# A change to a kernel

A Trainium2 kernel in raw Bass. Each change is traced through the code before it is run; then its result is given, and at the end why.

## The inputs

From the reference program:

~~~python
kernel_name = 'mk_gnn_resnorm_d1_gnn_r32_f2cac2'
_drawn_inputs = setup_inputs
def setup_inputs(seed: int=0):
    np.random.seed(seed)
    _w = jnp.asarray
    def _rec_inputs():
        import jax
        import jax.numpy as jnp
        _gk = jax.random.key(seed)
        x = -0.000202 + 1 * jax.random.normal(jax.random.fold_in(_gk, 1), (50000, 256), jnp.float32)
        src = jax.random.randint(jax.random.fold_in(_gk, 2), (50000,), 0, 50000, jnp.int32)
        dst = jnp.minimum((50000 * jax.random.uniform(jax.random.fold_in(_gk, 3), (50000,)) ** 2.0).astype(jnp.int32), 49999)
        _o = jnp.argsort(dst, stable=True)
        src = src[_o]
        dst = dst[_o]
        edge_attr_64 = -5.3897e-05 + 0.999841 * jax.random.normal(jax.random.fold_in(_gk, 12), (50000, 64), jnp.float32)
        edge_weight1 = jax.random.uniform(jax.random.fold_in(_gk, 13), (50000, 1), jnp.float32, 0.0, 0.999998)
        return (x, src, dst, edge_attr_64, edge_weight1)
    x, src, dst, edge_attr_64, edge_weight1 = _rec_inputs()
    def _L0_gnn_setup():
        import jax, jax.numpy as jnp
        import numpy as np
        LOG2 = float(np.log(2.0))
        def ssp(x):
            return jax.nn.softplus(x) - LOG2
        N_ATOMS, N_EDGES, N_HF, N_RBF = (25000, 12500, 256, 64)
        key = jax.random.key(seed)
        ks = jax.random.split(key, 16)
        s = 1.0 / np.sqrt(N_HF)
        sr = 1.0 / np.sqrt(N_RBF)
        return {'x': jax.random.normal(ks[0], (N_ATOMS, N_HF), jnp.float32), 'rbf': jax.random.normal(ks[1], (N_EDGES, N_RBF), jnp.float32), 'dist_cut': jax.random.uniform(ks[2], (N_EDGES, 1), jnp.float32), 'idx_i': jax.random.randint(ks[3], (N_EDGES,), 0, N_ATOMS), 'idx_j': jax.random.randint(ks[4], (N_EDGES,), 0, N_ATOMS), 'W_in2f': jax.random.normal(ks[5], (N_HF, N_HF), jnp.float32) * s, 'Wf1': jax.random.normal(ks[6], (N_RBF, N_HF), jnp.float32) * sr, 'bf1': jnp.zeros((N_HF,), jnp.float32), 'Wf2': jax.random.normal(ks[7], (N_HF, N_HF), jnp.float32) * s, 'bf2': jnp.zeros((N_HF,), jnp.float32), 'Wo1': jax.random.normal(ks[8], (N_HF, N_HF), jnp.float32) * s, 'bo1': jnp.zeros((N_HF,), jnp.float32), 'Wo2': jax.random.normal(ks[9], (N_HF, N_HF), jnp.float32) * s, 'bo2': jnp.zeros((N_HF,), jnp.float32)}
    _L0_gnn_all = _L0_gnn_setup()
    _L0_gnn_in = {k: v for k, v in _L0_gnn_all.items() if k in ('W_in2f', 'Wf1', 'bf1', 'Wf2', 'bf2', 'Wo1', 'bo1', 'Wo2', 'bo2')}
    del _L0_gnn_all
    return {'x': x, 'src': src, 'dst': dst, 'edge_attr_64': edge_attr_64, 'edge_weight1': edge_weight1, 'L0_gnn_W_in2f': _L0_gnn_in['W_in2f'], 'L0_gnn_Wf1': _L0_gnn_in['Wf1'], 'L0_gnn_bf1': _L0_gnn_in['bf1'], 'L0_gnn_Wf2': _L0_gnn_in['Wf2'], 'L0_gnn_bf2': _L0_gnn_in['bf2'], 'L0_gnn_Wo1': _L0_gnn_in['Wo1'], 'L0_gnn_bo1': _L0_gnn_in['bo1'], 'L0_gnn_Wo2': _L0_gnn_in['Wo2'], 'L0_gnn_bo2': _L0_gnn_in['bo2']}
def setup_inputs(seed=0):
    import zlib
    import numpy as np
    out = dict(_drawn_inputs(seed))
    spreads = {'L0_gnn_bf1': (0.0, 0.8),
     'L0_gnn_bf2': (0.0, 0.509),
     'L0_gnn_bo1': (0.0, 0.336),
     'L0_gnn_bo2': (0.0, 0.1)}
    factors = {}
    for name, (base, spread) in spreads.items():
        noise = np.random.default_rng([zlib.crc32(name.encode()), seed]).standard_normal(out[name].shape)
        drawn = base * np.exp(spread * noise) if base else spread * noise
        out[name] = jnp.asarray(drawn.astype(out[name].dtype))
    for name, factor in factors.items():
        out[name] = (out[name] * factor).astype(out[name].dtype)
    return out
~~~

## The kernel

This version passes the check below.

~~~python
from contextlib import ExitStack
import concourse.bass as bass
from concourse import mybir
ALU = mybir.AluOpType
ACT = mybir.ActivationFunctionType
F32 = mybir.dt.float32
F32R = mybir.dt.float32r
I32 = mybir.dt.int32
P = 128
R = 4
RING = 13
XRING = 12
ARING = 2
SRING = 2
AHEAD = 24
EARLY_CLEARS = 8
FIRST_CLEARS = 36
CLEARS_A_STEP = 16
LOG2 = 0.6931471805599453
LN_MAX = 40.0
EPS = 1e-5
class Group:
    def __init__(self, number, parity, nth, rows):
        self.n, self.par, self.nth, self.rows = number, parity, nth, rows
        self.p = rows // R
        self.slot = number % RING
        self.xs = number % XRING
        self.xnth = number // XRING + 1
        self.last = number - RING
def wait(eng, sem, value):
    if isinstance(value, int) and value <= 0:
        return
    eng.wait_ge(sem, value)
def build(nc, t, out):
    N, D = t["x"].shape
    E = N
    G, A = t["edge_attr_64"].shape[:2]
    H = D // P
    ROWS = R * P
    assert D == 2 * P and 2 * A == P and G == -(-E // ROWS) and E % R == 0
    TAIL = E - (G - 1) * ROWS
    def group(n):
        return Group(n, n % 2, n // 2 + 1, ROWS if n < G - 1 else TAIL)
    def run(*stages, before={}):
        for s in range(G + max(lag for _, lag in stages)):
            if s in before:
                before[s]()
            for stage, lag in stages:
                if 0 <= s - lag < G:
                    stage(group(s - lag))
    acc = nc.dram_tensor("acc", [N + R * P, D], F32, kind="Internal").ap()
    with ExitStack() as ctx:
        def sb(name, shape, dt=F32):
            return ctx.enter_context(nc.sbuf_tensor(name, shape, dt))
        def sem(name):
            return ctx.enter_context(nc.semaphore(name))
        pair = [ctx.enter_context(nc.psum_tensor(f"pair{i}", [P, 2, 512], F32)) for i in range(4)]
        bank = [pair[i // 2][:, i % 2] for i in range(8)]
        ident = sb("ident", [P, P])
        later = sb("later", [P, R, P])
        ones_r = sb("ones_r", [P, P], F32R)
        sums = sb("sums", [P, RING, R, D])
        w_in, wf2, wo1 = (sums[:, k // 2, k % 2 * H:(k % 2 + 1) * H] for k in range(3))
        w_in_h, w_in_l, wf2_h, wf2_l, wo1_h, wo1_l = (
            sb(n, [P, H, D], F32R) for n in ("w_in_h", "w_in_l", "wf2_h", "wf2_l", "wo1_h", "wo1_l"))
        wo2_h, wo2_l = w_in_h, w_in_l
        bo1, bo2, wf1, bo2_l = (sums[:, RING - 1, k] for k in range(4))
        bo2_h, ones = sums[:, RING - 2, 0].bitcast(F32R), sums[:, RING - 2, 1, 0:P]
        bo2_l = bo2_l.bitcast(F32R)
        wf1_h = sb("wf1_h", [P, D], F32R)
        wf1_hl = sb("wf1_hl", [P, D], F32R)
        bf1, bf2 = (sb(n, [P, H]) for n in ("bf1", "bf2"))
        neg_bf1 = sb("neg_bf1", [P, H])
        bf1_two = sb("bf1_two", [P, H, 2])
        bias_w = sb("bias_w", [P, H])
        bo2_hl = sb("bo2_hl", [P, D], F32R)
        src_i = sums[:, 2, 0:2].rearrange("p k d -> p (k d)")[:, 0:R * G].bitcast(I32).rearrange("p (r g) -> p r g", r=R)
        src_t, wgt_t = (sb(n, [P, R, G]) for n in ("src_t", "wgt_t"))
        dst_t = sb("dst_t", [P, R, G], I32)
        spare_i = sb("spare_i", [P, 1], I32)
        spare_f = sb("spare_f", [P, R])
        to_spare = sb("to_spare", [P, R, G])
        half = sb("half", [P, 1])
        neg_half = sb("neg_half", [P, R])
        CLEAR = 2
        fill = sb("fill", [P, CLEAR, D])
        attr = sb("attr", [P, ARING, ROWS])
        srcb = sb("srcb", [P, SRING, ROWS], I32)
        xg = sb("xg", [P, XRING, R, D])
        src_ix = [sb(f"src_ix{k}", [P, R], I32) for k in range(RING)]
        x_h, x_l = (sb(n, [P, 2, H, R, P], F32R) for n in ("x_h", "x_l"))
        a_h, a_l = (sb(n, [P, R, P], F32R) for n in ("a_h", "a_l"))
        zs, h_sb = (sb(n, [P, H, 512]) for n in ("zs", "h_sb"))
        ssp_h, ssp_l = (sb(n, [P, 2, H, R, P], F32R) for n in ("ssp_h", "ssp_l"))
        FROM = [0, 4, 7, 9]
        same = sb("same", [P, 2, R * (R + 1) // 2, P], F32R)
        alike = sb("alike", [P, 2, R])
        move = sb("move", [P, R])
        msg_h, msg_l = (sb(n, [P, H, R, P], F32R) for n in ("msg_h", "msg_l"))
        m_h, m_l = (sb(n, [P, R, D], F32R) for n in ("m_h", "m_l"))
        MRING, DEPTH, NRING = 4, 3, 4
        m_in = sums[:, 0:MRING]
        res = sums[:, MRING:MRING + DEPTH]
        normed = sums[:, MRING + DEPTH:MRING + DEPTH + NRING]
        x_in = xg
        grown = [zs, h_sb]
        ssp2 = [sums[:, MRING + DEPTH + NRING + k].rearrange("p r d -> p (r d)").rearrange("p (h n) -> p h n", h=H) for k in range(2)]
        ssp2_h, ssp2_l = ssp_h, ssp_l
        wo2 = attr[:, G % ARING].rearrange("p (h d) -> p h d", h=H)
        squares = srcb[:].rearrange("p u c -> p (u c)").bitcast(F32).rearrange("p (r d) -> p r d", d=D)
        total, neg_mean, square, veps, rstd = (sb(n, [P, DEPTH, R]) for n in ("total", "neg_mean", "square", "veps", "rstd"))
        dve_own = sem("dve_own")
        dst_in, src_in, wgt_in, tab_made = sem("dst_in"), sem("src_in"), sem("wgt_in"), sem("tab_made")
        bo1_in, fill_made, cleared = sem("bo1_in"), sem("fill_made"), sem("cleared")
        made = sem("made")
        bo2_zero, bo2_in = sem("bo2_zero"), sem("bo2_in")
        wf1_in, w_in_in, b_in, wf2_in, wo1_in, wo2_in = (sem(n) for n in ("wf1_in", "w_in_in", "b_in", "wf2_in", "wo1_in", "wo2_in"))
        w_in_cast, wf2_cast, wo1_cast, wo2_cast = (sem(n) for n in ("w_in_cast", "wf2_cast", "wo1_cast", "wo2_cast"))
        wf1_made, w_in_made, wf2_made, wo1_made, wo2_made = (sem(n) for n in ("wf1_made", "w_in_made", "wf2_made", "wo1_made", "wo2_made"))
        two_made, bias_ps, bias_made = sem("two_made"), sem("bias_ps"), sem("bias_made")
        attr_in = [sem(f"attr_in{u}") for u in range(ARING)]
        srcb_in = [sem(f"srcb_in{u}") for u in range(SRING)]
        xg_in = [sem(f"xg_in{u}") for u in range(XRING)]
        added = sem("added")
        src_ready = sem("src_ready")
        same_ready = sem("same_ready")
        move_ready = sem("move_ready")
        xt_ps = sem("xt_ps")
        xh_sb, xl_sb = sem("xh_sb"), sem("xl_sb")
        ah_sb, al_sb = sem("ah_sb"), sem("al_sb")
        z_ps = sem("z_ps")
        abs_sb, exp_sb, ln_sb, ssp_sb, ssph_sb, sspl_sb = (
            sem(n) for n in ("abs_sb", "exp_sb", "ln_sb", "ssp_sb", "ssph_sb", "sspl_sb"))
        h_ps, w_ps = sem("h_ps"), sem("w_ps")
        h_kept = sem("h_kept")
        msg_sb = sem("msg_sb")
        msgh_sb, msgl_sb = sem("msgh_sb"), sem("msgl_sb")
        m_ps = sem("m_ps")
        mh_sb, ml_sb = sem("mh_sb"), sem("ml_sb")
        y_ps, y_sb = sem("y_ps"), sem("y_sb")
        pool_step = sem("pool_step")
        m_got = [sem(f"m_got{u}") for u in range(MRING)]
        x_got = [sem(f"x_got{u}") for u in range(XRING)]
        mt_ps = sem("mt_ps")
        exp2, ln2, ssp2_sb, ssp2h_sb, ssp2l_sb = (sem(n) for n in ("exp2", "ln2", "ssp2_sb", "ssp2h_sb", "ssp2l_sb"))
        o_ps = sem("o_ps")
        res_sb, mean_sb = sem("res_sb"), sem("mean_sb")
        square_sb, square_dve = sem("square_sb"), sem("square_dve")
        veps_sb = sem("veps_sb")
        rstd_sb, norm_sb = sem("rstd_sb"), sem("norm_sb")
        stored = [sem(f"stored{u}") for u in range(NRING)]
        block = ctx.enter_context(nc.Block())
        CLEARS = N // P // CLEAR
        TABLES = 1 + R
        assert N // P % CLEAR == 0
        CLEAR_REST = len(range(CLEARS * CLEAR * P, N + R * P, CLEAR * P))
        def rows_of(ap, g):
            return ap[bass.ds(g.n * ROWS, g.rows)]
        def xg_count(g):
            return sum(16 * R for n in range(g.xs, g.n + 1, XRING))
        def col(table, r, g):
            return table[0:g.p, r, bass.ds(g.n, 1)]
        @block.sync
        def _(sp):
            def load_attr(n):
                g, u = group(n), n % ARING
                wait(sp, al_sb, n - ARING + 1)
                for k in range(2):
                    sp.dma_start(attr[k * A:(k + 1) * A, u], t["edge_attr_64"][n]).then_inc(attr_in[u], 16)
            def load_src(n):
                g, u = group(n), n % SRING
                wait(sp, same_ready, (n - SRING + 1) * R)
                sp.dma_start(srcb[:, u], t["src_rows"][n].partition_broadcast(P)).then_inc(srcb_in[u], 16)
            sp.dma_start(dst_t[:].rearrange("p r g -> p (r g)"), t["dst"].rearrange("p r g -> p (r g)")).then_inc(dst_in, 16)
            load_attr(0)
            sp.dma_start(bo1, t["L0_gnn_bo1"].partition_broadcast(P)).then_inc(bo1_in, 16)
            sp.dma_start(src_i.rearrange("p r g -> p (r g)"), t["src"].rearrange("p r g -> p (r g)")).then_inc(src_in, 16)
            sp.dma_start(wgt_t[:].rearrange("p r g -> p (r g)"), t["edge_weight1"].rearrange("p r g -> p (r g)")).then_inc(wgt_in, 16)
            load_attr(1)
            load_src(0)
            sp.wait_ge(fill_made, 1)
            clears = 0
            def clear_to(count):
                nonlocal clears
                for c in range(clears, min(count, CLEARS)):
                    sp.dma_start(acc[c * CLEAR * P:(c + 1) * CLEAR * P, :].rearrange("(p k) d -> p (k d)", k=CLEAR), fill[:, 0:CLEAR].rearrange("p k d -> p (k d)")).then_inc(cleared, 16)
                clears = max(clears, min(count, CLEARS))
            clear_to(EARLY_CLEARS)
            sp.wait_ge(xg_in[0], 16 * R)
            clear_to(FIRST_CLEARS)
            for a in range(CLEARS * CLEAR * P, N + R * P, CLEAR * P):
                b = min(a + CLEAR * P, N + R * P)
                sp.dma_start(acc[a:b, :].rearrange("(p k) d -> p (k d)", k=CLEAR), fill[0:(b - a) // CLEAR].rearrange("p k d -> p (k d)")).then_inc(cleared, 16)
            for n in range(2, G + 1):
                if n < G:
                    load_attr(n)
                load_src(n - 1)
                clear_to(FIRST_CLEARS + (n - 1) * CLEARS_A_STEP)
            assert clears == CLEARS
            wait(sp, al_sb, G - ARING + 1)
            sp.dma_start(wo2, t["L0_gnn_Wo2"]).then_inc(wo2_in, 16)
            def fetch_m(g):
                if g.n == 0:
                    sp.wait_ge(added, 16 * R * G)
                wait(sp, mt_ps, (g.n - MRING + 1) * H)
                sp.dma_start(m_in[0:g.p, g.n % MRING].rearrange("p r d -> p (r d)"), rows_of(acc, g).rearrange("(p r) d -> p (r d)", r=R)).then_inc(m_got[g.n % MRING], 16)
            def fetch_x(g):
                if g.n < XRING:
                    sp.wait_ge(xt_ps, 2 * max(n + 1 for n in range(G) if n % XRING == g.xs))
                wait(sp, res_sb, g.n - XRING + 1)
                sp.dma_start(x_in[0:g.p, g.xs].rearrange("p r d -> p (r d)"), rows_of(t["x"], g).rearrange("(p r) d -> p (r d)", r=R)).then_inc(x_got[g.xs], 16)
            def store(g):
                u = g.n % NRING
                sp.wait_ge(norm_sb, g.n + 1)
                sp.dma_start(rows_of(out, g).rearrange("(p r) d -> p (r d)", r=R), normed[0:g.p, u].rearrange("p r d -> p (r d)")).then_inc(stored[u], 16)
            for n in range(G - XRING, G):
                fetch_x(group(n % XRING))
            for s in range(G + 8):
                if s < G:
                    fetch_m(group(s))
                if 8 <= s:
                    store(group(s - 8))
                if XRING <= s - 1 < G:
                    fetch_x(group(s - 1))
            for u in range(NRING):
                sp.wait_ge(stored[u], 16 * len(range(u, G, NRING)))
        @block.gpsimd
        def _(pool):
            pool.memset(ident[:], 0.0).then_inc(pool_step, 1)
            pool.memset(later[:], 1.0).then_inc(pool_step, 1)
            pool.memset(neg_half[:], -0.5).then_inc(made, 1)
            pool.memset(half[:], 0.5).then_inc(made, 1)
            pool.memset(ones, 1.0).then_inc(made, 1)
            pool.memset(bo2, 0.0).then_inc(bo2_zero, 1)
            pool.iota(spare_i[:], [[0, 1]], base=N, channel_multiplier=1).then_inc(made, 1)
            pool.wait_ge(pool_step, 2)
            pool.affine_select(out=ident[:], in_=ident[:], compare_op=ALU.not_equal, fill=1.0, base=0,
                               pattern=[[-1, P]], channel_multiplier=1).then_inc(made, 1)
            pool.affine_select(out=later[:, 0], in_=later[:, 0], compare_op=ALU.is_ge, fill=0.0, base=0,
                               pattern=[[1, P]], channel_multiplier=-1).then_inc(made, 1)
            def gather(r):
                def stage(g):
                    if g.n == 0 and r == 0:
                        pool.wait_ge(dst_in, 16)
                    if r == 0:
                        wait(pool, xt_ps, (g.n - XRING + 1) * 2)
                    pool.indirect_dma_start(xg[0:g.p, g.xs, r], None, t["x"],
                                            bass.IndirectOffsetOnAxis(ap=dst_t[0:g.p, r, g.n:g.n + 1], axis=0)).then_inc(xg_in[g.xs], 16)
                return stage
            def scatter(r):
                def stage(g):
                    if r == 0:
                        if g.n == 0:
                            pool.wait_ge(cleared, 16 * (CLEARS + CLEAR_REST))
                        pool.wait_ge(src_ready, g.n + 1)
                        wait(pool, added, g.n * R * 16)
                    if r % 2 == 0:
                        pool.wait_ge(y_sb, g.n * 2 + r // 2 + 1)
                    pool.indirect_dma_start(acc, bass.IndirectOffsetOnAxis(ap=src_ix[g.slot][0:g.p, r:r + 1], axis=0),
                                            sums[0:g.p, g.slot, r], None, compute_op=ALU.add).then_inc(added, 16)
                return stage
            gathered = 0
            def gather_to(count):
                nonlocal gathered
                while gathered < min(count, G * R):
                    gather(gathered % R)(group(gathered // R))
                    gathered += 1
            gather_to(AHEAD * R)
            for n in range(G):
                for r in range(R):
                    scatter(r)(group(n))
                gather_to(AHEAD * R + (n + 1) * (G - AHEAD) * R // (G - 4))
            def norm(g):
                u = g.n % DEPTH
                pool.wait_ge(square_sb, g.n + 1)
                pool.wait_ge(square_dve, g.n + 1)
                pool.tensor_scalar(veps[0:g.p, u], square[0:g.p, u], 1.0 / D, EPS, ALU.mult, ALU.add).then_inc(veps_sb, 1)
                pool.wait_ge(veps_sb, g.n + 1)
                pool.tensor_tensor(rstd[0:g.p, u], veps[0:g.p, u], neg_half[0:g.p], ALU.pow).then_inc(rstd_sb, 1)
                pool.wait_ge(rstd_sb, g.n + 1)
                wait(pool, stored[g.n % NRING], g.n // NRING * 16)
                for r in range(R):
                    last = pool.tensor_scalar(normed[0:g.p, g.n % NRING, r], res[0:g.p, u, r], neg_mean[0:g.p, u, r:r + 1],
                                              rstd[0:g.p, u, r:r + 1], ALU.add, ALU.mult)
                last.then_inc(norm_sb, 1)
            run((norm, 0))
        @block.tensor
        def _(pe):
            pe.wait_ge(made, 6)
            def filter_bias():
                pe.wait_ge(two_made, 2)
                pe.wait_ge(wf2_in, 16)
                for m in range(H):
                    for k in range(H):
                        last = pe.matmul(bank[5][:, 2 * m:2 * m + 2], wf2[:, k, m * P:(m + 1) * P], bf1_two[:, k], start=k == 0, stop=k == H - 1)
                last.then_inc(bias_ps, 1)
            def three(o, stat_h, stat_l, mov_h, mov_l):
                terms = [ab for sh, sl, mh, ml in zip(stat_h, stat_l, mov_h, mov_l) for ab in ((sh, mh), (sh, ml), (sl, mh))]
                for n, (a, b) in enumerate(terms):
                    last = pe.matmul(o, a, b, start=n == 0, stop=n == len(terms) - 1)
                return last
            def turn_x(q):
                def stage(g):
                    pe.wait_ge(xg_in[g.xs], xg_count(g))
                    wait(pe, xl_sb, (g.n - 1) * 2 + q + 1)
                    for h in range(H):
                        for k in range(2):
                            c = (h * 2 + k) * P
                            last = pe.transpose(bank[q][:, c:c + g.p], xg[0:g.p, g.xs, 2 * q + k, h * P:(h + 1) * P], ident[0:g.p, 0:g.p])
                    last.then_inc(xt_ps, 1)
                return stage
            def filter1(g):
                if g.n == 0:
                    pe.wait_ge(wf1_made, 1)
                pe.wait_ge(al_sb, g.n + 1)
                wait(pe, sspl_sb, g.n * H)
                for h in range(H):
                    o = bank[2 + h][:].rearrange("m (r e) -> m r e", r=R)[:, :, 0:g.p]
                    pe.matmul(o, wf1_hl[:, h * P:(h + 1) * P], a_h[:, :, 0:g.p], start=True, stop=False)
                    last = pe.matmul(o, wf1_hl[:, h * P:(h + 1) * P], a_l[:, :, 0:g.p], start=False, stop=True)
                last.then_inc(z_ps, 1)
            def transposed(m, psum, w_h, w_l, in_h, in_l):
                cols = slice(m * P, (m + 1) * P)
                return three(psum, [w_h[:, k, cols] for k in range(H)], [w_l[:, k, cols] for k in range(H)], in_h, in_l)
            def h_of(m):
                def stage(g):
                    if g.n == 0:
                        pe.wait_ge(w_in_made, 1)
                    if m == 0:
                        pe.wait_ge(xl_sb, g.n * 2 + 2)
                    wait(pe, h_kept, g.n * H + m)
                    transposed(m, bank[4][:].rearrange("f (r e) -> f r e", r=R)[:, :, 0:g.p], w_in_h, w_in_l,
                               [x_h[:, g.par, k, :, 0:g.p] for k in range(H)], [x_l[:, g.par, k, :, 0:g.p] for k in range(H)]).then_inc(h_ps, 1)
                return stage
            def w_of(m):
                def stage(g):
                    if g.n == 0:
                        pe.wait_ge(wf2_made, 1)
                        pe.wait_ge(bias_made, 1)
                    if m == 0:
                        pe.wait_ge(sspl_sb, g.n * H + H)
                    wait(pe, msgl_sb, g.n * H + m)
                    transposed(m, bank[5][:].rearrange("f (r e) -> f r e", r=R)[:, :, 0:g.p], wf2_h, wf2_l,
                               [ssp_h[:, g.par, k, :, 0:g.p] for k in range(H)], [ssp_l[:, g.par, k, :, 0:g.p] for k in range(H)]).then_inc(w_ps, 1)
                return stage
            def out1(q):
                def stage(g):
                    if g.n == 0:
                        pe.wait_ge(wo1_made, 1)
                    if q == 0:
                        pe.wait_ge(msgl_sb, g.n * H + H)
                    wait(pe, ml_sb, g.n * R + 2 * q)
                    for k in range(2):
                        last = three(bank[6][0:g.p, k * D:(k + 1) * D],
                                     [msg_h[:, h, 2 * q + k, 0:g.p] for h in range(H)], [msg_l[:, h, 2 * q + k, 0:g.p] for h in range(H)],
                                     [wo1_h[:, h] for h in range(H)], [wo1_l[:, h] for h in range(H)])
                    last.then_inc(m_ps, 1)
                return stage
            def summed(q):
                def stage(g):
                    pe.wait_ge(ml_sb, g.n * R + 2 * q + 2)
                    if q == 0:
                        pe.wait_ge(same_ready, g.n * R + R)
                    wait(pe, y_sb, g.n * 2 + q)
                    for k in range(2):
                        b = 2 * q + k
                        o = bank[7][0:g.p, k * D:(k + 1) * D]
                        for a in range(b + 1):
                            for m in (m_h, m_l):
                                last = pe.matmul(o, same[0:g.p, g.par, FROM[a] + b - a, 0:g.p], m[0:g.p, a],
                                                 start=a == 0 and m is m_h, stop=a == b and m is m_l)
                    last.then_inc(y_ps, 1)
                return stage
            run((w_of(1), 2), (h_of(0), 1), (summed(1), 3), (out1(0), 2), (filter1, 0), (out1(1), 2), (turn_x(0), 0),
                (w_of(0), 1), (turn_x(1), 0), (h_of(1), 1), (summed(0), 2), before={1: filter_bias})
            def turn2(h):
                def stage(g):
                    pe.wait_ge(m_got[g.n % MRING], (g.n // MRING + 1) * 16)
                    wait(pe, ssp2_sb, g.n - 1)
                    for r in range(R):
                        last = pe.transpose(pair[g.par][:, h, r * P:r * P + g.p], m_in[0:g.p, g.n % MRING, r, h * P:(h + 1) * P], ident[0:g.p, 0:g.p])
                    last.then_inc(mt_ps, 1)
                return stage
            def out2(q):
                def stage(g):
                    if g.n == 0:
                        pe.wait_ge(wo2_made, 3)
                    pe.wait_ge(ssp2l_sb, g.n + 1)
                    wait(pe, res_sb, g.n - 1)
                    for k in range(2):
                        r = 2 * q + k
                        o = pair[2 + g.par][0:g.p, q, k * D:(k + 1) * D]
                        pe.matmul(o, ones_r[:, 0:g.p], bo2_hl[:], start=True, stop=False)
                        for h in range(H):
                            for sp2, w in ((ssp2_h, wo2_h), (ssp2_h, wo2_l), (ssp2_l, wo2_h)):
                                last = pe.matmul(o, sp2[:, g.par, h, r, 0:g.p], w[:, h, :], start=False, stop=h == H - 1 and sp2 is ssp2_l)
                    last.then_inc(o_ps, 1)
                return stage
            run((turn2(0), 0), (turn2(1), 0), (out2(0), 2), (out2(1), 2))
        @block.scalar
        def _(act):
            for k in range(2):
                act.dma_start(wf1[k * A:(k + 1) * A, :], t["L0_gnn_Wf1"]).then_inc(wf1_in, 16)
            for b, name in ((bf1, "L0_gnn_bf1"), (bf2, "L0_gnn_bf2")):
                act.dma_start(b[:], t[name]).then_inc(b_in, 16)
            for w, name, got in ((w_in, "L0_gnn_W_in2f", w_in_in), (wf2, "L0_gnn_Wf2", wf2_in), (wo1, "L0_gnn_Wo1", wo1_in)):
                act.dma_start(w, t[name]).then_inc(got, 16)
            act.wait_ge(bo2_zero, 1)
            act.dma_start(bo2[0:2], t["L0_gnn_bo2"].partition_broadcast(2)).then_inc(bo2_in, 16)
            act.preload_act_table_set("natural_log_exp_and_others")
            def weights():
                for w, wh, got, count, done in ((w_in, w_in_h, w_in_in, 16, w_in_cast), (wf2, wf2_h, wf2_in, 16, wf2_cast),
                                                (wo1, wo1_h, wo1_in, 16, wo1_cast)):
                    act.wait_ge(got, count)
                    act.activation(wh[:], w, ACT.Copy).then_inc(done, 1)
            def high(out_, in_, done):
                act.activation(out_, in_, ACT.Copy).then_inc(done, 1)
            def x_high(q):
                def stage(g):
                    act.wait_ge(xt_ps, g.n * 2 + q + 1)
                    wait(act, h_ps, (g.n - 1) * H)
                    high(x_h[:, g.par, :, 2 * q:2 * q + 2, 0:g.p], bank[q][:].rearrange("f (h k e) -> f h k e", h=H, k=2)[:, :, :, 0:g.p], xh_sb)
                return stage
            def a_high(g):
                act.wait_ge(attr_in[g.n % ARING], (g.n // ARING + 1) * 32)
                wait(act, z_ps, g.n)
                high(a_h[:, :, 0:g.p], attr[:, g.n % ARING].rearrange("f (r e) -> f r e", r=R)[:, :, 0:g.p], ah_sb)
            def absolute(h):
                def stage(g):
                    if g.n == 0:
                        act.wait_ge(b_in, 16 * 2)
                    act.wait_ge(z_ps, g.n + 1)
                    wait(act, ssp_sb, (g.n - 1) * H + h + 1)
                    act.activation(zs[:, h], bank[2 + h][:], ACT.Abs, bias=bf1[:, h:h + 1]).then_inc(abs_sb, 1)
                return stage
            def expo(h):
                def stage(g):
                    act.wait_ge(abs_sb, g.n * H + h + 1)
                    act.activation(zs[:, h], zs[:, h], ACT.Exp, scale=-1.0).then_inc(exp_sb, 1)
                return stage
            def loga(h):
                def stage(g):
                    act.wait_ge(exp_sb, g.n * H + h + 1)
                    act.activation(zs[:, h], zs[:, h], ACT.Ln, bias=half[:], scale=0.5).then_inc(ln_sb, 1)
                return stage
            def ssp_high(h):
                def stage(g):
                    act.wait_ge(ssp_sb, g.n * H + h + 1)
                    wait(act, w_ps, (g.n - 1) * H)
                    high(ssp_h[:, g.par, h], bank[2 + h][:].rearrange("m (r e) -> m r e", r=R), ssph_sb)
                return stage
            def keep_h(m):
                def stage(g):
                    act.wait_ge(h_ps, g.n * H + m + 1)
                    wait(act, msg_sb, (g.n - 1) * H + m + 1)
                    act.activation(h_sb[:, m], bank[4][:], ACT.Copy).then_inc(h_kept, 1)
                return stage
            def msg_high(m):
                def stage(g):
                    act.wait_ge(msg_sb, g.n * H + m + 1)
                    wait(act, m_ps, g.n * 2)
                    high(msg_h[:, m], bank[5][:].rearrange("f (r e) -> f r e", r=R), msgh_sb)
                return stage
            def m_high(q):
                def stage(g):
                    if g.n == 0:
                        act.wait_ge(wgt_in, 16)
                    act.wait_ge(m_ps, g.n * 2 + q + 1)
                    wait(act, y_ps, g.n * 2)
                    for k in range(2):
                        r = 2 * q + k
                        act.activation(m_h[0:g.p, r], bank[6][0:g.p, k * D:(k + 1) * D], ACT.Copy, scale=col(wgt_t, r, g)).then_inc(mh_sb, 1)
                return stage
            def keep_y(q):
                def stage(g):
                    act.wait_ge(y_ps, g.n * 2 + q + 1)
                    wait(act, added, (g.last + 1) * R * 16)
                    act.activation(sums[0:g.p, g.slot, 2 * q:2 * q + 2].rearrange("e k d -> e (k d)"), bank[7][0:g.p], ACT.Copy).then_inc(y_sb, 1)
                return stage
            run((keep_y(0), 3), (ssp_high(0), 1), (ssp_high(1), 1), (a_high, 0), (msg_high(1), 2), (keep_h(0), 1), (keep_y(1), 3),
                (m_high(0), 2), (absolute(0), 0), (absolute(1), 0), (expo(0), 0), (m_high(1), 2), (x_high(0), 0), (expo(1), 0),
                (loga(0), 0), (msg_high(0), 1), (x_high(1), 0), (keep_h(1), 1), (loga(1), 0), before={1: weights})
            act.wait_ge(wo2_in, 16)
            act.wait_ge(h_ps, G * H)
            act.activation(wo2_h[:], wo2, ACT.Copy).then_inc(wo2_cast, 1)
            def expo2(g):
                act.wait_ge(mt_ps, g.n * H + H)
                wait(act, ssp2_sb, g.n - 1)
                act.activation(grown[g.par][:].rearrange("m h n -> m (h n)"), pair[g.par][:].rearrange("m h n -> m (h n)"), ACT.Exp).then_inc(exp2, 1)
            def loga2(g):
                act.wait_ge(exp2, g.n + 1)
                z = grown[g.par][:].rearrange("m h n -> m (h n)")
                act.activation(z, z, ACT.Ln, bias=half[:]).then_inc(ln2, 1)
            def ssp2_high(g):
                act.wait_ge(ssp2_sb, g.n + 1)
                wait(act, o_ps, (g.n - 1) * 2)
                act.activation(ssp2_h[:, g.par].rearrange("m h r e -> m (h r e)"), ssp2[g.par][:].rearrange("m h n -> m (h n)"), ACT.Copy).then_inc(ssp2h_sb, 1)
            def deviation(g):
                u = g.n % DEPTH
                act.wait_ge(mean_sb, g.n + 1)
                wait(act, square_sb, g.n)
                wait(act, veps_sb, g.n - DEPTH + 1)
                for r in range(R - 1):
                    last = act.activation(squares[0:g.p, r], res[0:g.p, u, r], ACT.Square,
                                          bias=neg_mean[0:g.p, u, r:r + 1], accum_out=square[0:g.p, u, r:r + 1])
                last.then_inc(square_sb, 1)
            run((expo2, 0), (ssp2_high, 1), (loga2, 0), (deviation, 3))
        @block.vector
        def _(dve):
            def low(out_, whole, high, done, count=1):
                dve.tensor_tensor(out_, whole, high.bitcast(F32), ALU.subtract).then_inc(done, count)
            dve.wait_ge(bo1_in, 16)
            dve.tensor_scalar(fill[:], bo1.unsqueeze(1).to_broadcast([P, CLEAR, D]), LOG2, None, ALU.subtract).then_inc(fill_made, 1)
            dve.wait_ge(wf1_in, 16 * 2)
            dve.tensor_copy(wf1_h[:], wf1).then_inc(dve_own, 1)
            dve.tensor_copy(wf1_hl[0:A], wf1[0:A]).then_inc(dve_own, 1)
            dve.wait_ge(dve_own, 2)
            low(wf1_hl[A:P], wf1[A:P], wf1_h[A:P], wf1_made)
            def biases():
                dve.wait_ge(b_in, 16 * 2)
                for k in range(2):
                    dve.tensor_copy(bf1_two[:, :, k], bf1[:]).then_inc(two_made, 1)
                dve.tensor_scalar(neg_bf1[:], bf1[:], -1.0, None, ALU.mult).then_inc(dve_own, 1)
                dve.wait_ge(dve_own, 3)
            def first_weights():
                dve.wait_ge(w_in_cast, 1)
                low(w_in_l[:], w_in, w_in_h[:], w_in_made)
                dve.wait_ge(wf2_cast, 1)
                low(wf2_l[:], wf2, wf2_h[:], wf2_made)
                dve.wait_ge(bias_ps, 1)
                dve.tensor_tensor(bias_w[:], bf2[:], bank[5][:, 0:2 * H:2], ALU.add).then_inc(bias_made, 1)
                dve.wait_ge(bias_made, 1)
                tables()
            def tables():
                dve.wait_ge(wo1_cast, 1)
                low(wo1_l[:], wo1, wo1_h[:], wo1_made)
                dve.wait_ge(src_in, 16)
                dve.tensor_copy(src_t[:], src_i).then_inc(tab_made, 1)
                dve.wait_ge(made, 6)
                for r in range(R):
                    dve.tensor_scalar(spare_f[:, r:r + 1], spare_i[:], float(r * P), None, ALU.add).then_inc(dve_own, 1)
                dve.wait_ge(dve_own, 3 + R)
                dve.wait_ge(tab_made, 1)
                dve.wait_ge(wgt_in, 16)
                for r in range(R):
                    dve.tensor_scalar(to_spare[:, r], src_t[:, r], -1.0, spare_f[:, r:r + 1], ALU.mult, ALU.add).then_inc(tab_made, 1)
                dve.wait_ge(tab_made, TABLES)
            def second_weights():
                dve.tensor_copy(ones_r[:], ones).then_inc(wo2_made, 1)
                dve.wait_ge(bo2_in, 16)
                dve.tensor_copy(bo2_h, bo2).then_inc(dve_own, 1)
                dve.wait_ge(dve_own, 4 + R)
                low(bo2_l, bo2, bo2_h, dve_own)
                dve.wait_ge(dve_own, 5 + R)
                dve.tensor_scalar(bo2, bo2_l.bitcast(F32), ident[:, 1:2], None, ALU.mult).then_inc(dve_own, 1)
                dve.wait_ge(dve_own, 6 + R)
                dve.scalar_tensor_tensor(out=bo2_hl[:], in0=bo2_h.bitcast(F32), scalar=ident[:, 0:1], in1=bo2,
                                         op0=ALU.mult, op1=ALU.add).then_inc(wo2_made, 1)
            def x_low(q):
                def stage(g):
                    dve.wait_ge(xh_sb, g.n * 2 + q + 1)
                    wait(dve, h_ps, (g.n - 1) * H)
                    low(x_l[:, g.par, :, 2 * q:2 * q + 2, 0:g.p], bank[q][:].rearrange("f (h k e) -> f h k e", h=H, k=2)[:, :, :, 0:g.p],
                        x_h[:, g.par, :, 2 * q:2 * q + 2, 0:g.p], xl_sb)
                return stage
            def a_low(g):
                dve.wait_ge(ah_sb, g.n + 1)
                wait(dve, z_ps, g.n)
                low(a_l[:, :, 0:g.p], attr[:, g.n % ARING].rearrange("f (r e) -> f r e", r=R)[:, :, 0:g.p], a_h[:, :, 0:g.p], al_sb)
            def compare(a):
                def stage(g):
                    if a == 0:
                        dve.wait_ge(srcb_in[g.n % SRING], (g.n // SRING + 1) * 16)
                        wait(dve, y_ps, (g.n - 1) * 2)
                    sources = srcb[0:g.p, g.n % SRING].rearrange("x (r e) -> x r e", r=R)[:, :, 0:g.p]
                    dve.scalar_tensor_tensor(out=same[0:g.p, g.par, FROM[a]:FROM[a] + R - a, 0:g.p], in0=sources[:, a:R],
                                             scalar=col(src_t, a, g), in1=later[0:g.p, 0:R - a, 0:g.p], op0=ALU.is_equal, op1=ALU.mult,
                                             accum_out=alike[0:g.p, g.par, a:a + 1]).then_inc(same_ready, 1)
                return stage
            def target(g):
                dve.wait_ge(same_ready, g.n * R + R)
                dve.scalar_tensor_tensor(out=move[0:g.p], in0=alike[0:g.p, g.par], scalar=1.0,
                                         in1=to_spare[0:g.p, :, bass.ds(g.n, 1)].squeeze(2), op0=ALU.is_gt, op1=ALU.mult).then_inc(move_ready, 1)
                dve.wait_ge(move_ready, g.n + 1)
                wait(dve, added, (g.last + 1) * R * 16)
                dve.tensor_tensor(src_ix[g.slot][0:g.p], move[0:g.p], src_t[0:g.p, :, bass.ds(g.n, 1)].squeeze(2), ALU.add).then_inc(src_ready, 1)
            def message(m):
                def stage(g):
                    dve.wait_ge(h_kept, g.n * H + m + 1)
                    dve.wait_ge(w_ps, g.n * H + m + 1)
                    dve.scalar_tensor_tensor(out=bank[5][:], in0=bank[5][:], scalar=bias_w[:, m:m + 1], in1=h_sb[:, m],
                                             op0=ALU.add, op1=ALU.mult).then_inc(msg_sb, 1)
                return stage
            def msg_low(m):
                def stage(g):
                    dve.wait_ge(msgh_sb, g.n * H + m + 1)
                    wait(dve, m_ps, g.n * 2)
                    low(msg_l[:, m], bank[5][:].rearrange("f (r e) -> f r e", r=R), msg_h[:, m], msgl_sb)
                return stage
            def m_low(q):
                def stage(g):
                    wait(dve, y_ps, g.n * 2)
                    dve.wait_ge(mh_sb, g.n * R + 2 * q + 2)
                    for k in range(2):
                        r = 2 * q + k
                        dve.scalar_tensor_tensor(out=m_l[0:g.p, r], in0=bank[6][0:g.p, k * D:(k + 1) * D], scalar=col(wgt_t, r, g),
                                                 in1=m_h[0:g.p, r].bitcast(F32), op0=ALU.mult, op1=ALU.subtract).then_inc(ml_sb, 1)
                return stage
            def softplus(h):
                def stage(g):
                    dve.wait_ge(ln_sb, g.n * H + h + 1)
                    dve.scalar_tensor_tensor(out=bank[2 + h][:], in0=bank[2 + h][:], scalar=neg_bf1[:, h:h + 1], in1=zs[:, h],
                                             op0=ALU.max, op1=ALU.add).then_inc(ssp_sb, 1)
                return stage
            def ssp_low(h):
                def stage(g):
                    dve.wait_ge(ssph_sb, g.n * H + h + 1)
                    wait(dve, w_ps, (g.n - 1) * H)
                    low(ssp_l[:, g.par, h], bank[2 + h][:].rearrange("m (r e) -> m r e", r=R), ssp_h[:, g.par, h], sspl_sb)
                return stage
            run((softplus(1), 1), (message(1), 2), (a_low, 0), (ssp_low(0), 1), (msg_low(1), 2), (ssp_low(1), 1), (target, 2),
                (compare(0), 1), (compare(1), 1), (m_low(0), 2), (compare(2), 1), (compare(3), 1), (m_low(1), 2), (message(0), 1), (x_low(0), 0),
                (msg_low(0), 1), (softplus(0), 0), (x_low(1), 0), before={0: biases, 1: first_weights, 3: second_weights})
            dve.wait_ge(wo2_cast, 1)
            low(wo2_l[:], wo2, wo2_h[:], wo2_made)
            def softplus_2(g):
                dve.wait_ge(ln2, g.n + 1)
                wait(dve, ssp2l_sb, g.n - 1)
                dve.scalar_tensor_tensor(out=ssp2[g.par][:].rearrange("m h n -> m (h n)"), in0=grown[g.par][:].rearrange("m h n -> m (h n)"), scalar=LN_MAX,
                                         in1=pair[g.par][:].rearrange("m h n -> m (h n)"), op0=ALU.min, op1=ALU.max).then_inc(ssp2_sb, 1)
            def ssp2_low(g):
                dve.wait_ge(ssp2h_sb, g.n + 1)
                wait(dve, o_ps, (g.n - 1) * 2)
                low(ssp2_l[:, g.par].rearrange("m h r e -> m (h r e)"), ssp2[g.par][:].rearrange("m h n -> m (h n)"),
                    ssp2_h[:, g.par].rearrange("m h r e -> m (h r e)"), ssp2l_sb)
            def residual(g):
                u = g.n % DEPTH
                dve.wait_ge(x_got[g.xs], g.xnth * 16)
                wait(dve, norm_sb, g.n - DEPTH + 1)
                for r in range(R):
                    if r % 2 == 0:
                        dve.wait_ge(o_ps, g.n * 2 + r // 2 + 1)
                    last = dve.scalar_tensor_tensor(out=res[0:g.p, u, r], in0=x_in[0:g.p, g.xs, r], scalar=2.0,
                                                    in1=pair[2 + g.par][0:g.p, r // 2, (r % 2) * D:(r % 2 + 1) * D],
                                                    op0=ALU.mult, op1=ALU.add, accum_out=total[0:g.p, u, r:r + 1])
                last.then_inc(res_sb, 1)
                dve.wait_ge(res_sb, g.n + 1)
                dve.tensor_scalar(neg_mean[0:g.p, u], total[0:g.p, u], -1.0 / D, None, ALU.mult).then_inc(mean_sb, 1)
            def deviation_last(g):
                u, r = g.n % DEPTH, R - 1
                dve.wait_ge(mean_sb, g.n + 1)
                wait(dve, veps_sb, g.n - DEPTH + 1)
                wait(dve, square_dve, g.n)
                dve.scalar_tensor_tensor(out=squares[0:g.p, r], in0=res[0:g.p, u, r], scalar=neg_mean[0:g.p, u, r:r + 1], in1=res[0:g.p, u, r],
                                         op0=ALU.add, op1=ALU.mult, accum_out=square[0:g.p, u, r:r + 1]).then_inc(square_dve, 1)
            run((ssp2_low, 1), (deviation_last, 3), (softplus_2, 0), (residual, 2))
_OUT = (50000, 256)
def kernel(**inputs):
    import numpy as np
    import concourse.bacc as bacc
    from concourse.bass_utils import run_bass_kernel_spmd
    nc = bacc.Bacc("TRN2", target_bir_lowering=False, num_devices=1)
    arrays, t = {}, {}
    E = inputs["src"].shape[0]
    G = -(-E // (P * R))
    def by_group(a):
        a = np.asarray(a).reshape(E, -1)
        return np.concatenate([a, np.zeros((G * P * R - E, a.shape[1]), a.dtype)]).reshape(G, P, R, -1)
    laid = dict(inputs)
    laid["src_rows"] = by_group(inputs["src"]).transpose(0, 2, 1, 3).reshape(G, R * P)
    for name in ("src", "dst", "edge_weight1"):
        laid[name] = by_group(inputs[name]).reshape(G, P, R).transpose(1, 2, 0)
    laid["edge_attr_64"] = by_group(inputs["edge_attr_64"]).transpose(0, 3, 2, 1).reshape(G, -1, R * P)
    for name in ("W_in2f", "Wf2", "Wo1", "Wo2"):
        w = np.asarray(inputs["L0_gnn_" + name])
        laid["L0_gnn_" + name] = w.reshape(-1, P, w.shape[1]).transpose(1, 0, 2)
    for name in ("bf1", "bf2"):
        laid["L0_gnn_" + name] = np.asarray(inputs["L0_gnn_" + name]).reshape(-1, P).T
    for name, value in laid.items():
        a = np.ascontiguousarray(value)
        arrays[f"in_{name}"] = a
        t[name] = nc.dram_tensor(f"in_{name}", a.shape, mybir.dt.from_np(a.dtype), kind="ExternalInput").ap()
    out = nc.dram_tensor("out_0", _OUT, F32, kind="ExternalOutput").ap()
    build(nc, t, out)
    return run_bass_kernel_spmd(nc, [arrays], core_ids=[0]).results[0]["out_0"]
~~~

## The check

Each version is built for the chip and then run in the instruction-level simulator with its race detector on. The run must end, and the outputs must be finite and agree with the reference within bounds. A version can fail by a data race, a semaphore race, a deadlock, NaN or inf, wrong values, a read of memory that it has not written, or a refusal by the build. The simulator fills memory that was never written with NaN and refuses most reads of bytes that still belong to an earlier tile. The race detector takes semaphore waits and drains, with what follows from them, as order. Queue order serves between TensorE's matmuls and transposes, except in the row-tile case below; on another engine it does not order a compute instruction's write after an earlier compute instruction's read, whatever the distance. It also counts as data races, when nothing orders them, two engines on one PSUM bank and 32-partition quadrant, reads included; two matmuls from different row tiles of one tiling mode into one bank and quadrant; and two Pool instructions in which different Q7 cores both read or both write the same 16 partitions, the cores being counted from each operand's start partition. A wait on an engine's compute instruction covers its earlier compute instructions. Most reads of SBUF or PSUM bytes last written under another tensor's name are refused, padding included.

## Change 1, to the kernel above

~~~diff
--- before.py
+++ after.py
@@ -13,8 +13,8 @@
 ARING = 2
 SRING = 2
 AHEAD = 24
-EARLY_CLEARS = 8
 FIRST_CLEARS = 36
+IN_FLIGHT = 3
 CLEARS_A_STEP = 16
 LOG2 = 0.6931471805599453
 LN_MAX = 40.0
@@ -105,7 +105,7 @@
         x_in = xg
         grown = [zs, h_sb]
         ssp2 = [sums[:, MRING + DEPTH + NRING + k].rearrange("p r d -> p (r d)").rearrange("p (h n) -> p h n", h=H) for k in range(2)]
-        ssp2_h, ssp2_l = ssp_h, ssp_l
+        ssp2_h, ssp2_l = ([b[:, k] for k in range(2)] for b in (ssp_h, ssp_l))
         wo2 = attr[:, G % ARING].rearrange("p (h d) -> p h d", h=H)
         squares = srcb[:].rearrange("p u c -> p (u c)").bitcast(F32).rearrange("p (r d) -> p r d", d=D)
         total, neg_mean, square, veps, rstd = (sb(n, [P, DEPTH, R]) for n in ("total", "neg_mean", "square", "veps", "rstd"))
@@ -183,19 +183,22 @@
             def clear_to(count):
                 nonlocal clears
                 for c in range(clears, min(count, CLEARS)):
+                    wait(sp, cleared, (c - IN_FLIGHT + 1) * 16)
                     sp.dma_start(acc[c * CLEAR * P:(c + 1) * CLEAR * P, :].rearrange("(p k) d -> p (k d)", k=CLEAR), fill[:, 0:CLEAR].rearrange("p k d -> p (k d)")).then_inc(cleared, 16)
                 clears = max(clears, min(count, CLEARS))
-            clear_to(EARLY_CLEARS)
-            sp.wait_ge(xg_in[0], 16 * R)
+            def clear_rest():
+                for a in range(CLEARS * CLEAR * P, N + R * P, CLEAR * P):
+                    b = min(a + CLEAR * P, N + R * P)
+                    sp.dma_start(acc[a:b, :].rearrange("(p k) d -> p (k d)", k=CLEAR), fill[0:(b - a) // CLEAR].rearrange("p k d -> p (k d)")).then_inc(cleared, 16)
             clear_to(FIRST_CLEARS)
-            for a in range(CLEARS * CLEAR * P, N + R * P, CLEAR * P):
-                b = min(a + CLEAR * P, N + R * P)
-                sp.dma_start(acc[a:b, :].rearrange("(p k) d -> p (k d)", k=CLEAR), fill[0:(b - a) // CLEAR].rearrange("p k d -> p (k d)")).then_inc(cleared, 16)
             for n in range(2, G + 1):
                 if n < G:
                     load_attr(n)
                 load_src(n - 1)
-                clear_to(FIRST_CLEARS + (n - 1) * CLEARS_A_STEP)
+                if clears < CLEARS:
+                    clear_to(FIRST_CLEARS + (n - 1) * CLEARS_A_STEP)
+                    if clears == CLEARS:
+                        clear_rest()
             assert clears == CLEARS
             wait(sp, al_sb, G - ARING + 1)
             sp.dma_start(wo2, t["L0_gnn_Wo2"]).then_inc(wo2_in, 16)
@@ -371,8 +374,8 @@
                                                  start=a == 0 and m is m_h, stop=a == b and m is m_l)
                     last.then_inc(y_ps, 1)
                 return stage
-            run((w_of(1), 2), (h_of(0), 1), (summed(1), 3), (out1(0), 2), (filter1, 0), (out1(1), 2), (turn_x(0), 0),
-                (w_of(0), 1), (turn_x(1), 0), (h_of(1), 1), (summed(0), 2), before={1: filter_bias})
+            run((w_of(1), 2), (summed(1), 3), (turn_x(0), 0), (turn_x(1), 0), (out1(0), 2), (h_of(0), 1), (filter1, 0),
+                (w_of(0), 1), (out1(1), 2), (h_of(1), 1), (summed(0), 2), before={1: filter_bias})
             def turn2(h):
                 def stage(g):
                     pe.wait_ge(m_got[g.n % MRING], (g.n // MRING + 1) * 16)
@@ -393,7 +396,7 @@
                         pe.matmul(o, ones_r[:, 0:g.p], bo2_hl[:], start=True, stop=False)
                         for h in range(H):
                             for sp2, w in ((ssp2_h, wo2_h), (ssp2_h, wo2_l), (ssp2_l, wo2_h)):
-                                last = pe.matmul(o, sp2[:, g.par, h, r, 0:g.p], w[:, h, :], start=False, stop=h == H - 1 and sp2 is ssp2_l)
+                                last = pe.matmul(o, sp2[g.par][:, h, r, 0:g.p], w[:, h, :], start=False, stop=h == H - 1 and sp2 is ssp2_l)
                     last.then_inc(o_ps, 1)
                 return stage
             run((turn2(0), 0), (turn2(1), 0), (out2(0), 2), (out2(1), 2))
@@ -477,9 +480,9 @@
                     wait(act, added, (g.last + 1) * R * 16)
                     act.activation(sums[0:g.p, g.slot, 2 * q:2 * q + 2].rearrange("e k d -> e (k d)"), bank[7][0:g.p], ACT.Copy).then_inc(y_sb, 1)
                 return stage
-            run((keep_y(0), 3), (ssp_high(0), 1), (ssp_high(1), 1), (a_high, 0), (msg_high(1), 2), (keep_h(0), 1), (keep_y(1), 3),
-                (m_high(0), 2), (absolute(0), 0), (absolute(1), 0), (expo(0), 0), (m_high(1), 2), (x_high(0), 0), (expo(1), 0),
-                (loga(0), 0), (msg_high(0), 1), (x_high(1), 0), (keep_h(1), 1), (loga(1), 0), before={1: weights})
+            run((x_high(0), 1), (keep_y(0), 3), (x_high(1), 1), (ssp_high(0), 1), (msg_high(1), 2), (ssp_high(1), 1), (keep_y(1), 3),
+                (a_high, 0), (m_high(0), 2), (keep_h(0), 1), (absolute(0), 0), (absolute(1), 0), (expo(0), 0), (expo(1), 0),
+                (loga(0), 0), (loga(1), 0), (msg_high(0), 1), (m_high(1), 2), (keep_h(1), 1), before={1: weights})
             act.wait_ge(wo2_in, 16)
             act.wait_ge(h_ps, G * H)
             act.activation(wo2_h[:], wo2, ACT.Copy).then_inc(wo2_cast, 1)
@@ -494,7 +497,7 @@
             def ssp2_high(g):
                 act.wait_ge(ssp2_sb, g.n + 1)
                 wait(act, o_ps, (g.n - 1) * 2)
-                act.activation(ssp2_h[:, g.par].rearrange("m h r e -> m (h r e)"), ssp2[g.par][:].rearrange("m h n -> m (h n)"), ACT.Copy).then_inc(ssp2h_sb, 1)
+                act.activation(ssp2_h[g.par].rearrange("m h r e -> m (h r e)"), ssp2[g.par][:].rearrange("m h n -> m (h n)"), ACT.Copy).then_inc(ssp2h_sb, 1)
             def deviation(g):
                 u = g.n % DEPTH
                 act.wait_ge(mean_sb, g.n + 1)
@@ -530,7 +533,6 @@
                 dve.wait_ge(bias_ps, 1)
                 dve.tensor_tensor(bias_w[:], bf2[:], bank[5][:, 0:2 * H:2], ALU.add).then_inc(bias_made, 1)
                 dve.wait_ge(bias_made, 1)
-                tables()
             def tables():
                 dve.wait_ge(wo1_cast, 1)
                 low(wo1_l[:], wo1, wo1_h[:], wo1_made)
@@ -618,9 +620,10 @@
                     wait(dve, w_ps, (g.n - 1) * H)
                     low(ssp_l[:, g.par, h], bank[2 + h][:].rearrange("m (r e) -> m r e", r=R), ssp_h[:, g.par, h], sspl_sb)
                 return stage
-            run((softplus(1), 1), (message(1), 2), (a_low, 0), (ssp_low(0), 1), (msg_low(1), 2), (ssp_low(1), 1), (target, 2),
-                (compare(0), 1), (compare(1), 1), (m_low(0), 2), (compare(2), 1), (compare(3), 1), (m_low(1), 2), (message(0), 1), (x_low(0), 0),
-                (msg_low(0), 1), (softplus(0), 0), (x_low(1), 0), before={0: biases, 1: first_weights, 3: second_weights})
+            run((x_low(0), 1), (message(1), 2), (x_low(1), 1), (msg_low(1), 2), (ssp_low(0), 1), (ssp_low(1), 1), (a_low, 0),
+                (compare(0), 2), (m_low(0), 2), (compare(1), 2), (compare(2), 2), (message(0), 1), (compare(3), 2), (softplus(0), 0),
+                (msg_low(0), 1), (softplus(1), 0), (m_low(1), 2), (target, 2),
+                before={0: biases, 1: first_weights, 2: tables, 3: second_weights})
             dve.wait_ge(wo2_cast, 1)
             low(wo2_l[:], wo2, wo2_h[:], wo2_made)
             def softplus_2(g):
@@ -631,8 +634,8 @@
             def ssp2_low(g):
                 dve.wait_ge(ssp2h_sb, g.n + 1)
                 wait(dve, o_ps, (g.n - 1) * 2)
-                low(ssp2_l[:, g.par].rearrange("m h r e -> m (h r e)"), ssp2[g.par][:].rearrange("m h n -> m (h n)"),
-                    ssp2_h[:, g.par].rearrange("m h r e -> m (h r e)"), ssp2l_sb)
+                low(ssp2_l[g.par].rearrange("m h r e -> m (h r e)"), ssp2[g.par][:].rearrange("m h n -> m (h n)"),
+                    ssp2_h[g.par].rearrange("m h r e -> m (h r e)"), ssp2l_sb)
             def residual(g):
                 u = g.n % DEPTH
                 dve.wait_ge(x_got[g.xs], g.xnth * 16)
~~~

### Trace

1. The hunks in order.
- Constants: `EARLY_CLEARS` goes, `IN_FLIGHT = 3` comes.
- `ssp2_h, ssp2_l` become lists of two parity views of `ssp_h`, `ssp_l`; the matmul in `out2`, the copy in `ssp2_high` and the subtract in `ssp2_low` index them by `g.par`.
- SP: each clear first waits on `cleared`; the wait on `xg_in[0]` goes; the remainder clears move into `clear_rest`.
- PE, ACT and DVE get new stage orders. `x_high`, `x_low` go from lag 0 to 1, `compare` from 1 to 2, `softplus(1)` from 1 to 0. `tables` moves from step 1 to step 2.

2. Clear counts. N = 50000 gives `CLEARS` = 390 // 2 = 195, ending at row 49920. `clear_rest` walks 49920, 50176, 50432: sizes 256, 256, 80, so `fill[0:128]`, `fill[0:128]`, `fill[0:40]`. `CLEAR_REST` = 3, and Pool waits for 16 * 198 = 3168. In the loop n = 10 reaches 36 + 9*16 = 180, and n = 11 reaches min(196, 195) and calls `clear_rest` once. The total is met and no row is left out.

3. The new throttle: `wait(sp, cleared, (c - IN_FLIGHT + 1) * 16)`, then a DMA with `.then_inc(cleared, 16)`. For c = 0, 1, 2 the value is -16, 0... precisely -32, -16, 0, and `wait` returns. At c = 3 SP waits for 16 with clears 0, 1 and 2 all outstanding on that one semaphore. Which increment satisfies it? Clear 0, clear 1 or clear 2 may.

At c = 4 the value is 32 with clears 0 to 3 issued; any two of them suffice, or partial counts of several. A middle trip, c = 100, waits for 1568 = 98 completions with 100 issued, and c = 194 waits for 3072 = 192 with 194 issued. So at every trip from c = 3 two clears beyond the number awaited can already be in flight.

Does the SP queue order them? The Trainium skill's DMA page says completion is not FIFO per issuing engine, and that DMAs in flight sharing one semaphore can together fill a count before the intended one has landed. So queue order does not identify the increment. Nothing else lies between: the loop has only this wait and the DMA. The wait can be met by different increments.

4. Does data hang on that wait? The clears write disjoint rows and only read `fill`, which `fill_made` orders. Pool's first scatter waits for the full 3168. Contents stay right; the fault is in the semaphore's meaning alone.

5. Do earlier waits of the same kind exist? `scatter` waits for `n*R*16`, all increments issued so far. `stored`, `m_got`, `srcb_in` and `attr_in` have one semaphore per slot, and each refill follows consumption. Those waits are met only by a complete set, so step 3 introduces a new kind of wait.

6. Could scatters and SP lock? Scatters start after SP's n = 11, where `load_src(10)` needs `same_ready` ≥ 36, the compares of groups 0 to 8. `compare(0)` of group 8 needs `y_ps` ≥ 14, and `keep_y` and `target` wait on `added` only from group 13 (`g.last` ≥ 0). Enough groups run without scatters. In general, `load_attr(s)` follows `load_src(s-2)`, which needs compares of group s-4, made in DVE step s-2. No cycle.

7. The new stage orders, step s.
- PE begins `w_of(1)` of s-2 (needs `msg_low(0)`, previous DVE step), then `summed(1)` of s-3 needs `keep_y(0)` of s-3, second on ACT; before it `x_high(0)` of s-1 needs `xt_ps` from PE step s-1. Clear.
- `turn_x(0)` of s needs `x_low(0)` of s-1, first on DVE. `turn_x(1)` needs `x_low(1)`, behind `message(1)` of s-2, fed by `w_of(1)` already issued.
- `out1(0)` needs `msg_low(1)`, fed by `msg_high(1)` behind `ssp_high(0)`, whose `softplus(0)` ran in step s-1.
- `filter1` of s needs `a_low` of s, behind `a_high`, behind `keep_y(1)` of s-3, fed by `summed(1)`.
- - `out1(1)` needs `m_low(0)`, fed by `m_high(0)` and behind `compare(0)`; `h_of(1)` needs `keep_h(0)`; `summed(0)` needs `compare(3)`, behind `message(0)` of s-1, fed by `w_of(0)`. All lie earlier.
- Counter order: each pair still increments 0 before 1 within a group, so thresholds such as `g.n * H + h + 1` name the intended instruction.

8. `tables` at step 2. First `compare` is group 0 at step 2, after `dve.wait_ge(tab_made, TABLES)`; `m_low` also starts there, after `wgt_in`. `out1(0)` of group 0 at PE step 2 waits for `wo1_made`, which `tables` gives without needing PE. `dve_own` counts 3, then 7, then 8 = 4 + R in `second_weights`. `src_i` lies in `sums` slot 2, overwritten by `keep_y` of group 2 only after its compares.

9. Same-engine write after read on DVE: `move` is rewritten by the next `target`. The earlier `tensor_tensor` reader precedes that group's compares, and `same_ready` is awaited, which covers it. `alike[par]` is read before `move_ready`, awaited inside `target`. Banks 0 and 1: `x_low` waits for `xh_sb`, and `turn_x` for `xl_sb`, so the engines stay apart.

10. Views: `ssp_h[:, k]` is [P, H, R, P]; `[g.par][:, h, r, 0:g.p]` names the same bytes as before, and `sp2 is ssp2_l` compares list objects, so `stop` is unchanged. The removed `xg_in[0]` wait ordered only pacing; `fetch_x` has its own `xt_ps` wait.

11. Weighing: the schedules, tables and views hold. The `cleared` wait at c = 3, early in the kernel, can be met by any of three unordered DMA completions, on every schedule. The forecast is a semaphore race there; the remaining doubt is whether the detector takes DMA increments from one queue as ordered.

Verdict before the run: it fails with a semaphore race (chance of passing: 22 in 100).

### Result

The version failed with a semaphore race.

~~~text
SemaphoreRace: SP (I-66) waits for semaphore $107 cleared >= 16, which can be met by SP (I-62) (incremented it to 16) and also by SP (I-64) (incremented it to 48): on hardware the wait may pass after either.
~~~

## Trying a fix

Step 3 found this fault: I-66 is the wait at c = 3 on $107 `cleared`, and I-62 and I-64 are two of the clears sharing it. A repair needs one semaphore per in-flight clear, with Pool counting all of them; step 5's per-slot waits have that form.

~~~diff
--- before.py
+++ after.py
@@ -112,5 +112,6 @@
         dve_own = sem("dve_own")
         dst_in, src_in, wgt_in, tab_made = sem("dst_in"), sem("src_in"), sem("wgt_in"), sem("tab_made")
-        bo1_in, fill_made, cleared = sem("bo1_in"), sem("fill_made"), sem("cleared")
+        bo1_in, fill_made = sem("bo1_in"), sem("fill_made")
+        cleared = [sem(f"cleared{u}") for u in range(IN_FLIGHT)]
         made = sem("made")
         bo2_zero, bo2_in = sem("bo2_zero"), sem("bo2_in")
@@ -184,11 +185,11 @@
                 nonlocal clears
                 for c in range(clears, min(count, CLEARS)):
-                    wait(sp, cleared, (c - IN_FLIGHT + 1) * 16)
-                    sp.dma_start(acc[c * CLEAR * P:(c + 1) * CLEAR * P, :].rearrange("(p k) d -> p (k d)", k=CLEAR), fill[:, 0:CLEAR].rearrange("p k d -> p (k d)")).then_inc(cleared, 16)
+                    wait(sp, cleared[c % IN_FLIGHT], c // IN_FLIGHT * 16)
+                    sp.dma_start(acc[c * CLEAR * P:(c + 1) * CLEAR * P, :].rearrange("(p k) d -> p (k d)", k=CLEAR), fill[:, 0:CLEAR].rearrange("p k d -> p (k d)")).then_inc(cleared[c % IN_FLIGHT], 16)
                 clears = max(clears, min(count, CLEARS))
             def clear_rest():
                 for a in range(CLEARS * CLEAR * P, N + R * P, CLEAR * P):
                     b = min(a + CLEAR * P, N + R * P)
-                    sp.dma_start(acc[a:b, :].rearrange("(p k) d -> p (k d)", k=CLEAR), fill[0:(b - a) // CLEAR].rearrange("p k d -> p (k d)")).then_inc(cleared, 16)
+                    sp.dma_start(acc[a:b, :].rearrange("(p k) d -> p (k d)", k=CLEAR), fill[0:(b - a) // CLEAR].rearrange("p k d -> p (k d)")).then_inc(cleared[a // (CLEAR * P) % IN_FLIGHT], 16)
             clear_to(FIRST_CLEARS)
             for n in range(2, G + 1):
@@ -255,5 +256,6 @@
                     if r == 0:
                         if g.n == 0:
-                            pool.wait_ge(cleared, 16 * (CLEARS + CLEAR_REST))
+                            for u in range(IN_FLIGHT):
+                                pool.wait_ge(cleared[u], 16 * len(range(u, CLEARS + CLEAR_REST, IN_FLIGHT)))
                         pool.wait_ge(src_ready, g.n + 1)
                         wait(pool, added, g.n * R * 16)
~~~

Before clear c, its slot has received only the `c // IN_FLIGHT` clears that the wait counts, so no other completion can meet it; three stay the limit in `clear_to`. The rest take indices 195 to 197, giving 66 clears a slot, and Pool waits for 1056 on each. Two more semaphores are allocated. The new stage orders, never run past this message, are the larger risk, but their waits recount without a cycle. Chance of passing: 87 in 100.

The patched version passed the check.

The pass confirms the cure: each wait by SP now counts every increment so far issued on its slot (not run on a chip). It adds no more order than the throttle intended. The try says that a repair needs one semaphore per in-flight clear, which is too strict: on one semaphore, a wait for every clear issued so far before each batch of three would also be met by one full set only (not run). `clear_rest` still issues its three clears without a wait, so up to six clears can be in flight there; a slot wait before each would mend that. The new stage orders passed together; no run tested one alone.

## Why change 1 failed

The deciding rule is the message's: a wait that different increments can meet is a semaphore race. Among DMA increments such as these, an uncounted one is safe only if it is ordered after the wait or after the increments counted. Before the change SP did not wait on `cleared`; only Pool did, for its full total.

By the code a chip could lose only the exact limit on clears in flight (not run): the clears write disjoint rows, `fill` stays unchanged, and Pool's total still guards the scatters.

The trace in hindsight. The forecast before the run was right, and step 3 decided it; its values for c = 4, 100 and 194 recount. Step 4 rightly kept the data harm out. Step 5 is right about the waits that it lists, but `wait(act, added, (g.last + 1) * R * 16)` also asks for part of a count; it is safe because Pool awaits each group's increments before it issues the next group's. The result settles the doubt left in step 11: DMA increments from one SP queue are not taken as ordered. In the run of the patched version no second fault showed behind the first.

To carry over. When a change throttles DMAs by waiting for part of the count on a semaphore that several in-flight DMAs share, check whether the awaited value equals the sum of all increments that are not ordered after the wait; if not, and if nothing orders the extra ones after the counted ones, different completions can meet it, and one semaphore per in-flight slot is a cure.
